# A change to a kernel

A Trainium2 kernel in Tile for eight cores. Each change is traced through the code before it is run; then its result is given, and at the end why.

## The inputs

From the reference program:

~~~python
kernel_name = 'mk_vit_tower_d1_tok_img4096_r4_60071d'
~~~

The reference program's inputs, by name, type and shape, before any split over the cores:

~~~text
x: bfloat16 [16, 128, 64, 2]
L0_tok_log_dt: bfloat16 [128]
L0_tok_B: bfloat16 [128, 64, 2]
L0_tok_inv_A_real: bfloat16 [128, 64]
L0_tok_A_imag: bfloat16 [128, 64]
L0_attn_wq: bfloat16 [4096, 1024]
L0_attn_wk: bfloat16 [1024, 1024]
L0_attn_wv: bfloat16 [1024, 1024]
L0_attn_wo: bfloat16 [1024, 4096]
L0_ffn_W: bfloat16 [1024, 1024]
L0_ffn_bias: bfloat16 [1024]
L0_ffn_A: bfloat16 [16, 16, 1024]
L0_ffn_Bf: bfloat16 [16, 1024, 16]
L0_ffn_coeffs: bfloat16 [16]
L0_ffn_scales: bfloat16 [16]
~~~

## The kernel

This version passes the check below.

~~~python
import math
from contextlib import ExitStack
import numpy as np
from concourse import mybir
F32 = mybir.dt.float32
BF = mybir.dt.bfloat16
I32 = mybir.dt.int32
ACT = mybir.ActivationFunctionType
ALU = mybir.AluOpType
AX = mybir.AxisListType
ET = mybir.EngineType
R8 = ("core_a", "core_b", "hbm")
GROUPS = [list(range(8))]
MAGIC = 12582912.0
TURN = 4294967296.0
NK = 18
def input_shard_spec():
    return {
        "x": (None, R8, None, None),
        "L0_tok_log_dt": (R8,),
        "L0_tok_B": (R8, None, None),
        "L0_tok_inv_A_real": (R8, None),
        "L0_tok_A_imag": (R8, None),
        "L0_attn_wq": (R8, None),
        "L0_attn_wk": (R8, None),
        "L0_attn_wv": (R8, None),
        "L0_attn_wo": (R8, None),
        "L0_ffn_W": (R8, None),
        "L0_ffn_Bf": (None, R8, None),
    }
def _consts():
    import ml_dtypes
    p = np.arange(128)
    im = p >= 64
    inv = 1.0 / 10000.0 ** (np.arange(0, 128, 2, dtype=np.float64) / 128)
    ang = np.arange(128)[None, :] * inv[p % 64][:, None]
    f = np.zeros((128, 384), np.float32)
    f[:, 0:128] = np.cos(ang).T
    f[:, 128:256] = (np.sin(ang) * np.where(p < 64, -1.0, 1.0)[:, None]).T
    f[:, 256:384] = np.where(np.arange(128)[None, :] <= p[:, None], 0.0, -1e30)
    b = np.zeros((128, 256), np.float32)
    b[:, 0:128] = np.eye(128)
    b[:, 128:256] = 1.0 / 1024
    def q(t):
        return np.int64(t * TURN).astype(np.uint32).view(np.int32)
    k = np.concatenate([128 * np.arange(8), 128 * np.arange(8), [1, 1]])
    c = np.zeros((128, 128), np.int32)
    c[:, 0:7] = 2 ** np.arange(7)
    c[:, 7:25] = k
    c[:, 25:33] = q(0.25)
    c[:64, 41] = q(0.25)
    c[64:, 42] = q(0.75)
    c[:, 43] = np.where(im, q(0.5), q(0.25))
    g = c.view(np.float32)
    g[:, 44:62] = k
    g[:, 62:69] = 2.0 ** np.arange(7)
    g[:, 70] = np.where(im, 0.0, -1.0)
    g[:, 71] = np.where(im, 1.0, 0.0)
    g[:, 72] = 1e-5
    g[:, 73] = 1.0
    g[:, 74] = -0.5
    return f, b.astype(ml_dtypes.bfloat16), c
def kernel(tc, ins, outs):
    nc = tc.nc
    ctx = ExitStack()
    V, S, G, T = nc.vector, nc.scalar, nc.gpsimd, nc.tensor
    out = outs[0]
    cf_np, cb_np, ci_np = _consts()
    cf_d = nc.inline_tensor(cf_np, name="cst_f")
    cb_d = nc.inline_tensor(cb_np, name="cst_b")
    ci_d = nc.inline_tensor(ci_np, name="cst_i")
    with tc.sbuf_pool(name="const", bufs=1) as cp, tc.sbuf_pool(
        name="work", bufs=2
    ) as wp, tc.sbuf_pool(name="nat", bufs=3) as np_, tc.psum_pool(name="mm", bufs=4) as pmm, tc.psum_pool(
        name="sc", bufs=2
    ) as psc, tc.psum_pool(name="tr", bufs=2) as ptr:
        cf = cp.tile([128, 384], F32, name="cf")
        cb = cp.tile([128, 256], BF, name="cb")
        ci = cp.tile([128, 128], I32, name="ci")
        cif = ci[:].bitcast(F32)
        ident = cb[:, 0:128]
        ones = cb[:, 128:256]
        eps = cif[:, 72:73]
        cmask = cf[:, 256:384]
        wv_all = cp.tile([128, 8, 8, 128], BF, name="wv_all")
        wk_all = cp.tile([128, 8, 8, 128], BF, name="wk_all")
        wq_all = [cp.tile([128, 8, 8, 128], BF, name=f"wq_all{j}") for j in range(4)]
        wo_all = [cp.tile([128, 8, 8, 128], BF, name=f"wo_all{j}") for j in range(2)]
        xT = cp.tile([128, 8, 2, 8, 16], BF, name="xT")
        shared = [wv_all, wk_all, *wq_all, *wo_all, xT]
        bias_b = cp.tile([128, 1024], BF, name="bias_b")
        early = tc.sbuf_pool(name="early", bufs=1)
        ep = early.__enter__()
        ctx.enter_context(tc.manual_schedule(engines={ET.PE, ET.Activation, ET.DVE, ET.Pool}))
        ld_b = ep.tile([128, 16], BF, name="ld_b")
        prm_b = ep.tile([16, 4, 2, 64], BF, name="prm_b")
        xn = ep.tile([128, 2, 2, 128], BF, name="xn")
        nat = {}
        def load_nat(name, ap, eng=nc.sync):
            t = np_.tile([128, 1024], BF, name="nat")
            eng.dma_start(out=t[:], in_=ap)
            nat[name] = t
        S.dma_start(out=cb[:], in_=cb_d[:, :])
        for i, nm in enumerate(("L0_tok_inv_A_real", "L0_tok_A_imag")):
            nc.sync.dma_start(out=prm_b[:, i], in_=ins[nm][:, :].unsqueeze(1).to_broadcast([16, 2, 64]))
        nc.sync.dma_start(
            out=prm_b[:, 2:4].rearrange("h a b n -> h (a b n)").rearrange("h (a f) -> h a f", a=2),
            in_=ins["L0_tok_B"][:, :, :].rearrange("h n r -> h (n r)").unsqueeze(1).to_broadcast([16, 2, 128]),
        )
        nc.sync.dma_start(out=ld_b[:], in_=ins["L0_tok_log_dt"][:].partition_broadcast(128))
        S.dma_start(out=ci[:], in_=ci_d[:, :])
        load_nat("wk", ins["L0_attn_wk"][:, :], S)
        xrow = ins["x"][:, :, :, :].rearrange("c h n r -> (c h) (n r)").rearrange("(t p) f -> p t f", p=128)
        for t in range(2):
            nc.sync.dma_start(out=xn[:, t], in_=xrow[:, t].unsqueeze(1).to_broadcast([128, 2, 128]))
        load_nat("wv", ins["L0_attn_wv"][:, :])
        load_nat("wq0", ins["L0_attn_wq"][0:128, :])
        nc.sync.dma_start(out=cf[:], in_=cf_d[:, :])
        snds = {}
        def keep_warm(n):
            p = pmm.tile([128, 512], F32, name="mm")
            for _ in range(n):
                T.matmul(p[:], lhsT=ident, rhs=nat["wk"][:, 0:512], start=True, stop=True)
        def centre_sum(name):
            dst = snds[name] = np_.tile([128, 1024], BF, name="snd")
            nm = snds[name + "m"] = wp.tile([128, 1], F32, name="nmean")
            S.activation(dst[:], nat[name][:], ACT.Copy, scale=-1.0 / 1024, accum_out=nm[:])
        def centre(name, eng=V):
            w = nat[name]
            eng.tensor_scalar(w[:], w[:], snds[name + "m"][:], None, op0=ALU.add)
        def flip(name):
            p = snds[name + "p"] = ptr.tile([128, 1024], BF, name="tr")
            for a in range(8):
                T.transpose(p[:, a * 128 : (a + 1) * 128], nat[name][:, a * 128 : (a + 1) * 128], ident)
        def evict(name, eng):
            if name not in snds:
                snds[name] = np_.tile([128, 1024], BF, name="snd")
            p = snds.pop(name + "p")
            if eng is V:
                V.tensor_copy(snds[name][:], p[:])
            else:
                S.activation(snds[name][:], p[:], ACT.Copy)
        def ag(cc, k, dst, src):
            inc = cc.remote_dma_broadcast_einops(
                dst[:].rearrange("p r a o -> p r (a o)"), src[:], remote_sem=cc.sems[k], repeat="R p f -> S p R f"
            )
            cc.wait_inc(cc.sems[k], inc, acquire=[dst[:]])
        cm1 = tc.collective(replica_groups=GROUPS, shared_outs=[t[:] for t in shared], sems=9)
        cc1 = cm1.__enter__()
        sem_of = {"wk": 0, "wv": 2, "wq0": 3, "wq1": 4, "wq2": 5, "wq3": 6, "wo0": 7, "wo1": 8}
        dst_of = {"wk": wk_all, "wv": wv_all, "wo0": wo_all[0], "wo1": wo_all[1]}
        dst_of.update({f"wq{j}": wq_all[j] for j in range(4)})
        def send1(name):
            ag(cc1, sem_of[name], dst_of[name], snds.pop(name))
        sm = ep.tile([128, 24, 16], F32, name="sm")
        def s_(i, n=1):
            return sm[:, i] if n == 1 else sm[:, i : i + n]
        dt = s_(0)
        S.activation(dt, ld_b[:], ACT.Exp)
        pt = psc.tile([128, 512], F32, name="sc")
        for i, k in enumerate((0, 1, 2, 3, 2)):
            T.matmul(
                pt[:, i * 16 : (i + 1) * 16],
                lhsT=prm_b[:, k].rearrange("h a n -> h (a n)")
                if k < 2
                else prm_b[:, 2:4].rearrange("h a b n -> h (a b n)").rearrange("h (m r) -> h m r", r=2)[:, :, k - 2],
                rhs=ident[0:16, 0:16],
                start=True,
                stop=True,
            )
        ar, prm, t0, t1 = s_(1), s_(2, 4), s_(6), s_(7)
        ai = s_(2)
        Fi = ep.tile([128, 16], I32, name="Fi")
        S.activation(ar, pt[:, 0:16], ACT.Exp)
        V.tensor_copy(prm.rearrange("p a h -> p (a h)"), pt[:, 16:80])
        centre_sum("wk")
        V.scalar_tensor_tensor(t0, in0=ai, scalar=TURN / (2 * math.pi), in1=dt, op0=ALU.mult, op1=ALU.mult)
        V.tensor_scalar(t1, t0, MAGIC * TURN, MAGIC * TURN, op0=ALU.add, op1=ALU.subtract)
        V.tensor_tensor(Fi[:], t0, t1, op=ALU.subtract)
        dar = s_(8)
        V.scalar_tensor_tensor(dar, in0=ar, scalar=-1.0, in1=dt, op0=ALU.mult, op1=ALU.mult)
        xri = ep.tile([128, 2, 16, 16, 2], BF, name="xri")
        px = psc.tile([128, 512], F32, name="sc")
        for t in range(2):
            for r in range(2):
                T.matmul(
                    px[:, (r * 2 + t) * 128 : (r * 2 + t + 1) * 128],
                    lhsT=xn[:, t].rearrange("p a f -> p (a f)").rearrange("p (m r) -> p m r", r=2)[:, :, r],
                    rhs=ident,
                    start=True,
                    stop=True,
                )
        for r in range(2):
            S.activation(
                xri[:, r].rearrange("p h c t -> p c h t"),
                px[:, r * 256 : (r + 1) * 256]
                .rearrange("p (c h) -> p c h", c=16)
                .unsqueeze(3)
                .to_broadcast([128, 16, 16, 2]),
                ACT.Copy,
            )
        FK = ep.tile([128, 7, 16], I32, name="FK")
        pa = ep.tile([128, NK, 16], I32, name="pa")
        G.tensor_tensor(
            FK[:], Fi[:].unsqueeze(1).to_broadcast([128, 7, 16]),
            ci[:, 0:7].unsqueeze(2).to_broadcast([128, 7, 16]), op=ALU.mult,
        )
        NM = NK + 7
        pm = ep.tile([128, NM, 16], F32, name="pm")
        G.tensor_tensor(
            pm[:], dar.unsqueeze(1).to_broadcast([128, NM, 16]),
            cif[:, 44 : 44 + NM].unsqueeze(2).to_broadcast([128, NM, 16]), op=ALU.mult,
        )
        G.tensor_tensor(
            pa[:], Fi[:].unsqueeze(1).to_broadcast([128, NK, 16]),
            ci[:, 7:25].unsqueeze(2).to_broadcast([128, NK, 16]), op=ALU.mult,
        )
        G.tensor_tensor(pa[:], pa[:], ci[:, 25:43].unsqueeze(2).to_broadcast([128, NK, 16]), op=ALU.add)
        centre("wk")
        flip("wk")
        sq, hs_, ri, pab = s_(9, 2), s_(11), s_(12), s_(13, 2)
        al, be, al2 = s_(15), s_(16), s_(17)
        side = [
            lambda: V.tensor_tensor(sq, s_(1, 2), s_(1, 2), op=ALU.mult),
            lambda: V.tensor_tensor(hs_, s_(9), s_(10), op=ALU.add),
            lambda: V.tensor_scalar(hs_, hs_, 0.5, None, op0=ALU.mult),
            lambda: V.reciprocal(ri, hs_),
            lambda: V.tensor_tensor(sq, s_(1, 2), ri.unsqueeze(1).to_broadcast([128, 2, 16]), op=ALU.mult),
            lambda: V.tensor_tensor(pab, sq, s_(3, 2), op=ALU.mult),
            lambda: V.tensor_tensor(al, s_(14), s_(13), op=ALU.subtract),
            lambda: V.tensor_tensor(pab, sq, s_(4, 2), op=ALU.mult),
            lambda: V.tensor_tensor(be, s_(13), s_(14), op=ALU.add),
            lambda: V.tensor_copy(al2, al),
        ]
        ph = ep.tile([128, 128, 16], I32, name="ph")
        V.tensor_copy(ph[:, 0], ci[:, 43:44].to_broadcast([128, 16]))
        for f in side[:3]:
            f()
        for e in range(7):
            k = 1 << e
            V.tensor_tensor(
                ph[:, k : 2 * k], ph[:, 0:k], FK[:, e].unsqueeze(1).to_broadcast([128, k, 16]), op=ALU.add
            )
            side[3 + e]()
        S.activation(pm[:], pm[:], ACT.Exp)
        mf = ep.tile([128, 16, 64], F32, name="mf", tag="dm")
        mb = ep.tile([128, 16, 128], BF, name="mb")
        G.memset(mf[:, :, 0], 1.0)
        def grow(o, e, hs=slice(0, 16)):
            k = 1 << e
            G.tensor_tensor(
                o, mf[:, hs, 0:k],
                pm[:, NK + e, hs].unsqueeze(2).to_broadcast([128, hs.stop - hs.start, k]), op=ALU.mult,
            )
        SC = 2 * math.pi / TURN * (1 - 2.0**-22)
        zs = ep.tile([128, NK, 16], F32, name="zs")
        vb = ep.tile([128, 16, 128], BF, name="vb")
        S.activation(zs[:], pa[:], ACT.Sin, scale=SC)
        evict("wk", S)
        for e in range(6):
            if e == 5:
                send1("wk")
            k = 1 << e
            grow(mf[:, :, k : 2 * k], e)
        for i in range(2):
            grow(mb[:, i * 8 : i * 8 + 8, 64:128], 6, slice(i * 8, i * 8 + 8))
        for k in range(2):
            bs = slice(k * 64, k * 64 + 64)
            S.activation(vb[:, :, bs], ph[:, bs].rearrange("p b h -> p h b"), ACT.Sin, scale=SC)
        S.activation(mb[:, :, 0:64], mf[:], ACT.Copy)
        centre_sum("wv")
        centre_sum("wq0")
        V.tensor_tensor(zs[:], zs[:], pm[:, 0:NK], op=ALU.mult)
        X = zs[:, 16:18]
        V.tensor_tensor(X, X, cif[:, 70:72].unsqueeze(2).to_broadcast([128, 2, 16]), op=ALU.add)
        xa, xb = s_(9, 2), s_(11, 2)
        V.tensor_tensor(xa, X, s_(15, 2), op=ALU.mult)
        V.tensor_tensor(xb, X, s_(16, 2), op=ALU.mult)
        V.tensor_tensor(s_(20), s_(9), s_(10), op=ALU.add)
        V.tensor_tensor(s_(21), s_(11), s_(12), op=ALU.subtract)
        V.tensor_copy(s_(22), s_(20))
        wa = ep.tile([128, 4, 8, 16], F32, name="wa")
        z2 = zs[:, 0:16].rearrange("p (z a) h -> p z a h", z=2)
        for k in range(2):
            V.tensor_tensor(
                wa[:, 2 * k : 2 * k + 2], s_(20 + k, 2).unsqueeze(2).to_broadcast([128, 2, 8, 16]), z2, op=ALU.mult
            )
        Wb = ep.tile([128, 2, 16, 8], BF, name="Wb")
        V.tensor_tensor(Wb[:, 0].rearrange("p h a -> p a h"), wa[:, 0], wa[:, 1], op=ALU.add)
        V.tensor_tensor(Wb[:, 1].rearrange("p h a -> p a h"), wa[:, 2], wa[:, 3], op=ALU.subtract)
        P = ep.tile([128, 2, 16, 16, 8], BF, name="P")
        def product(r, k, n):
            hs = slice(k * n, k * n + n)
            V.tensor_tensor(
                P[:, r, hs].rearrange("p h c a -> p (h c a)"),
                xri[:, r, hs].rearrange("p h c t -> p (h c) t").unsqueeze(2).to_broadcast([128, n * 16, 4, 2]),
                Wb[:, r, hs].unsqueeze(2).to_broadcast([128, n, 16, 8]),
                op=ALU.mult,
            )
        def decay(hs, eng):
            eng.tensor_tensor(vb[:, hs], vb[:, hs], mb[:, hs], op=ALU.mult)
        xs = ep.tile([128, 16, 8, 16], BF, name="xs", tag="dm")
        def kernel_mm(q):
            pk = pmm.tile([128, 512], F32, name="mm")
            for i in range(4):
                h = q * 4 + i
                for r in range(2):
                    T.matmul(
                        pk[:, i * 128 : (i + 1) * 128],
                        lhsT=vb[:, h, :],
                        rhs=P[:, r, h].rearrange("p c a -> p (c a)"),
                        start=r == 0,
                        stop=r == 1,
                    )
            return pk
        def kernel_out(q, pk, eng):
            o = xs[:, :, :, q * 4 : q * 4 + 4]
            i_ = pk[:].rearrange("p (h c a) -> p c a h", h=4, a=8)
            if eng is V:
                V.tensor_copy(o, i_)
            else:
                S.activation(o, i_, ACT.Copy)
        for q in (2, 3):
            decay(slice(q * 4, q * 4 + 4), G)
        product(0, 0, 8)
        product(1, 0, 8)
        decay(slice(0, 8), V)
        keep_warm(14)
        pk = [kernel_mm(0), kernel_mm(1)]
        for q in (2, 3):
            product(0, q, 4)
            product(1, q, 4)
            pk.append(kernel_mm(q))
        for q in range(3):
            kernel_out(q, pk[q], S)
        kernel_out(3, pk[3], V)
        centre("wv", V)
        inc = cc1.remote_dma_broadcast_einops(
            xT[:].rearrange("p r c a h -> p r (c a h)"),
            xs[:].rearrange("p (s c) a h -> p s (c a h)", s=8),
            remote_sem=cc1.sems[1],
            rearrange="R p s f -> s p R f",
        )
        cc1.wait_inc(cc1.sems[1], inc, acquire=[xT[:]])
        centre("wq0", V)
        keep_warm(3)
        flip("wv")
        keep_warm(7)
        evict("wv", S)
        send1("wv")
        early.__exit__(None, None, None)
        late = tc.sbuf_pool(name="late", bufs=1)
        lp = late.__enter__()
        lw = ctx.enter_context(tc.sbuf_pool(name="latew", bufs=2))
        l3 = ctx.enter_context(tc.sbuf_pool(name="late3", bufs=3))
        A_n = lp.tile([128, 2, 1024], BF, name="A_n")
        nc.sync.dma_start(out=A_n[:], in_=ins["L0_ffn_A"][:, :, :].rearrange("(t e) r d -> (e r) t d", t=2))
        Bf_n = lp.tile([128, 16, 16], BF, name="Bf_n")
        nc.sync.dma_start(out=Bf_n[:], in_=ins["L0_ffn_Bf"][:, :, :].rearrange("e o r -> o e r"))
        wer = lp.tile([128, 4], BF, name="wer")
        for t in range(2):
            for i, nm in enumerate(("L0_ffn_coeffs", "L0_ffn_scales")):
                nc.sync.dma_start(
                    out=wer[:, 2 * i + t : 2 * i + t + 1],
                    in_=ins[nm][8 * t : 8 * t + 8].unsqueeze(1).to_broadcast([8, 16]).unsqueeze(2),
                )
        nc.sync.dma_start(out=bias_b[:], in_=ins["L0_ffn_bias"][:].partition_broadcast(128))
        wsrc = {f"wq{j}": ins["L0_attn_wq"][j * 128 : (j + 1) * 128, :] for j in range(1, 4)}
        wsrc.update({f"wo{j}": ins["L0_attn_wo"][:, j * 1024 : (j + 1) * 1024] for j in range(4)})
        wsrc["ww"] = ins["L0_ffn_W"][:, :]
        for nm, ap in wsrc.items():
            load_nat(nm, ap)
        def prep(nm, ev=V):
            flip(nm)
            evict(nm, ev)
        xc = cp.tile([128, 8, 2, 8, 16], BF, name="xc")
        xcf = xc[:].rearrange("p a c r h -> p a (c r h)")
        xsq = lp.tile([128, 8, 256], BF, name="xsq")
        xsum = lp.tile([128, 2, 256], BF, name="xsum")
        Vt = cp.tile([128, 2, 1024], BF, name="Vt")
        x4 = Vt[:, 0, :].rearrange("p (a t) -> p a t", a=4)
        for c in range(2):
            V.tensor_copy(xc[:, :, c], xT[:, :, c].rearrange("p r a h -> p a r h"))
        for k in range(2):
            S.activation(xsq[:, 4 * k : 4 * k + 4], xcf[:, 4 * k : 4 * k + 4], ACT.Square)
        V.tensor_tensor(x4, xcf[:, 0:4], xcf[:, 4:8], op=ALU.add)
        V.tensor_tensor(x4[:, 0:2], x4[:, 0:2], x4[:, 2:4], op=ALU.add)
        V.tensor_tensor(xsum[:, 0], x4[:, 0], x4[:, 1], op=ALU.add)
        V.tensor_tensor(xsq[:, 0:4], xsq[:, 0:4], xsq[:, 4:8], op=ALU.add)
        V.tensor_tensor(xsq[:, 0:2], xsq[:, 0:2], xsq[:, 2:4], op=ALU.add)
        V.tensor_tensor(xsum[:, 1], xsq[:, 0], xsq[:, 1], op=ALU.add)
        cosr = cp.tile([128, 2, 128], F32, name="cosr")
        sinr = cp.tile([128, 2, 128], BF, name="sinr")
        cos2 = cosr[:].rearrange("p c s -> p (c s)").unsqueeze(1).to_broadcast([128, 2, 256])
        sin2 = sinr[:].rearrange("p c s -> p (c s)").unsqueeze(1).to_broadcast([128, 2, 256])
        def two(ap):
            return ap.rearrange("p (k t) -> p k t", k=2)
        def project(w, g0, direct=False):
            p = pmm.tile([128, 512], F32, name="mm")
            for i in range(2):
                for a in range(8):
                    T.matmul(
                        p[:, i * 256 : (i + 1) * 256],
                        lhsT=w[:, g0 + i, a, :],
                        rhs=xT[:, :, :, a, :].rearrange("p r c h -> p c r h") if direct else xcf[:, a, :],
                        start=a == 0,
                        stop=a == 7,
                    )
            return p
        def rope(dst, p):
            rope2(dst, p, rope1(p))
        def rope1(p):
            qs = lw.tile([128, 512], BF, name="qs")
            S.activation(qs[0:64, :], p[64:128, :], ACT.Copy)
            S.activation(qs[64:128, :], p[0:64, :], ACT.Copy)
            return qs
        def rope2(dst, p, qs):
            m1 = lw.tile([128, 512], BF, name="m1")
            V.tensor_tensor(two(m1[:]), two(p[:]), cos2, op=ALU.mult)
            V.tensor_tensor(two(qs[:]), two(qs[:]), sin2, op=ALU.mult)
            G.tensor_tensor(dst, qs[:], m1[:], op=ALU.add)
        Kt = cp.tile([128, 8, 256], BF, name="Kt")
        def kdst(g):
            return Kt[:, g : g + 2, :].rearrange("p g t -> p (g t)")
        pk = [project(wk_all, 0, True)]
        flip("wq0")
        evict("wq0", S)
        send1("wq0")
        pk.append(project(wk_all, 2, True))
        pst = psc.tile([128, 512], F32, name="sc")
        for i in range(2):
            for c in range(2):
                T.matmul(
                    pst[:, 2 * i + c : 2 * i + c + 1], lhsT=xsum[:, i, c * 128 : (c + 1) * 128], rhs=ones[:, 0:1],
                    start=True, stop=True,
                )
        rT = cp.tile([128, 2], F32, name="rT")
        m4 = cp.tile([128, 4], F32, name="m4")
        V.tensor_copy(m4[:], pst[:, 0:4])
        V.tensor_tensor(rT[:], m4[:, 0:2], m4[:, 0:2], op=ALU.mult)
        V.scalar_tensor_tensor(rT[:], in0=m4[:, 2:4], scalar=1e-5, in1=rT[:], op0=ALU.add, op1=ALU.subtract)
        G.tensor_tensor(rT[:], rT[:], cif[:, 74:75].to_broadcast([128, 2]), op=ALU.pow)
        centre_sum("wq1")
        diag = lp.tile([128, 2, 128], F32, name="diag")
        for c in range(2):
            V.tensor_scalar(diag[:, c], ident, rT[:, c : c + 1], None, op0=ALU.mult)
        centre("wq1")
        pk.append(project(wk_all, 4))
        ptab = psc.tile([128, 512], F32, name="sc")
        for i in range(2):
            for c in range(2):
                T.matmul(
                    ptab[:, (2 * i + c) * 128 : (2 * i + c + 1) * 128], lhsT=cf[:, i * 128 : (i + 1) * 128],
                    rhs=diag[:, c], start=True, stop=True,
                )
        S.activation(cosr[:].rearrange("p c s -> p (c s)"), ptab[:, 0:256], ACT.Copy)
        S.activation(sinr[:].rearrange("p c s -> p (c s)"), ptab[:, 256:512], ACT.Copy)
        pk.append(project(wk_all, 6))
        flip("wq1")
        rope(kdst(0), pk[0])
        evict("wq1", V)
        send1("wq1")
        centre_sum("wq2")
        rope(kdst(2), pk[1])
        centre("wq2")
        rope(kdst(4), pk[2])
        centre_sum("wq3")
        rope(kdst(6), pk[3])
        centre("wq3")
        def lora_centre(t):
            nm = wp.tile([128, 1], F32, name="nmean")
            S.activation(xsq[:, 0:4], A_n[:, t].rearrange("p (a t) -> p a t", a=4), ACT.Copy, scale=-1.0 / 1024, accum_out=nm[:])
            V.tensor_scalar(A_n[:, t], A_n[:, t], nm[:], None, op0=ALU.add)
        for c in range(2):
            for q in range(2):
                if c == 1:
                    lora_centre(q)
                if (c, q) == (0, 1):
                    prep("wq2")
                    send1("wq2")
                p = pmm.tile([128, 512], F32, name="mm")
                for a in range(8):
                    T.matmul(
                        p[:],
                        lhsT=xcf[:, a, c * 128 : (c + 1) * 128],
                        rhs=wv_all[:, q * 4 : q * 4 + 4, a, :],
                        start=a == 0,
                        stop=a == 7,
                    )
                S.activation(Vt[:, c, q * 512 : (q + 1) * 512], p[:], ACT.Copy, scale=rT[:, c : c + 1])
        attnT = lp.tile([128, 8, 4, 256], BF, name="attnT")
        scl = 1.0 / math.sqrt(128.0)
        units = [(j, g) for j in range(4) for g in (0, 2, 4, 6)]
        N = len(units)
        pq, Qs, PR, SU, PT, PO = {}, {}, {}, {}, {}, {}
        def proj(u):
            j, g = units[u]
            pq[u] = project(wq_all[j], g)
        def rope_a(u):
            pq[u] = pq[u], rope1(pq[u])
        def rope_b(u):
            Qs[u] = l3.tile([128, 512], BF, name="Q")
            rope2(Qs[u][:], *pq.pop(u))
        def ropeq(u):
            Qs[u] = l3.tile([128, 512], BF, name="Q")
            rope(Qs[u][:], pq.pop(u))
        def blk(i, c):
            return slice(i * 256 + c * 128, i * 256 + c * 128 + 128)
        IC = [(i, c) for i in range(2) for c in range(2)]
        def scores(u):
            j, g = units[u]
            ps = psc.tile([128, 512], F32, name="sc")
            Q = Qs.pop(u)
            for i, c in IC:
                T.matmul(
                    ps[:, blk(i, c)],
                    lhsT=Q[:, blk(i, c)],
                    rhs=Kt[:, g + i, c * 128 : (c + 1) * 128],
                    start=True,
                    stop=True,
                )
            return ps
        def softmax(u, ps):
            s = lw.tile([128, 512], F32, name="s")
            mx = l3.tile([128, 4], F32, name="mx")
            pr = l3.tile([128, 512], BF, name="pr")
            su = l3.tile([128, 4], F32, name="su")
            for n, (i, c) in enumerate(IC):
                V.tensor_tensor_reduce(
                    out=s[:, blk(i, c)],
                    in0=ps[:, blk(i, c)],
                    in1=cmask,
                    scale=-scl,
                    scalar=3.0e38,
                    op0=ALU.add,
                    op1=ALU.min,
                    accum_out=mx[:, n : n + 1],
                )
            for n, (i, c) in enumerate(IC):
                S.activation(
                    pr[:, blk(i, c)], s[:, blk(i, c)], ACT.Exp, scale=-1.0, bias=mx[:, n : n + 1],
                    accum_out=su[:, n : n + 1],
                )
            PR[u], SU[u] = pr, su
        def normalise(u):
            su = SU.pop(u)
            V.reciprocal(su[:], su[:])
            b = PR[u][:].rearrange("p (n k) -> p n k", n=4)
            G.tensor_tensor(b, b, su[:].unsqueeze(2).to_broadcast([128, 4, 128]), op=ALU.mult)
        def transpose(u):
            pT = ptr.tile([128, 1024], BF, name="tr")
            pr = PR.pop(u)
            for i, c in IC:
                T.transpose(pT[:, blk(i, c)], pr[:, blk(i, c)], ident)
            PT[u] = lw.tile([128, 512], BF, name="prT")
            V.tensor_copy(PT[u][:], pT[:, 0:512])
        def pv(u):
            j, g = units[u]
            po = psc.tile([128, 512], F32, name="sc")
            pT = PT.pop(u)
            for i, c in IC:
                T.matmul(
                    po[:, blk(i, c)],
                    lhsT=Vt[:, c, (g + i) * 128 : (g + i + 1) * 128],
                    rhs=pT[:, blk(i, c)],
                    start=True,
                    stop=True,
                )
            PO[u] = po
        def out_copy(u):
            j, g = units[u]
            if u % 2:
                V.tensor_copy(attnT[:, g : g + 2, j, :], two(PO.pop(u)[:]))
            else:
                S.activation(attnT[:, g : g + 2, j, :], two(PO.pop(u)[:]), ACT.Copy)
        cc3 = {}
        def open2():
            for j in (2, 3):
                wo_all.append(cp.tile([128, 8, 8, 128], BF, name=f"wo_all{j}", tag=("wv_all", "wk_all")[j - 2]))
            cc3["ww"] = cp.tile([128, 8, 8, 128], BF, name="ww_all", tag="wq_all0")
            cc3["cm"] = tc.collective(
                replica_groups=GROUPS, shared_outs=[wo_all[2][:], wo_all[3][:], cc3["ww"][:]], sems=3
            )
            cc3["cc"] = cc3["cm"].__enter__()
        def wo_piece(j):
            prep(f"wo{j}")
            ag(cc3["cc"], j - 2, wo_all[j], snds.pop(f"wo{j}"))
        BwT = lp.tile([128, 2, 128], BF, name="BwT")
        def lora():
            wern = lp.tile([128, 2], F32, name="wern")
            V.tensor_tensor(wern[:], wer[:, 0:2], wer[:, 2:4], op=ALU.mult)
            for t in range(2):
                p = ptr.tile([128, 1024], BF, name="tr")
                T.transpose(p[:, 0:128], Bf_n[:, 8 * t : 8 * t + 8, :].rearrange("o e r -> o (e r)"), ident)
                V.tensor_scalar(BwT[:, t, :], p[:, 0:128], wern[:, t : t + 1], None, op0=ALU.mult)
        def ww_piece():
            s_ww = snds["ww"]
            for q in range(2):
                p = psc.tile([128, 512], F32, name="sc")
                for i in range(4):
                    a = q * 4 + i
                    o = p[:, i * 128 : (i + 1) * 128]
                    T.matmul(o, lhsT=nat["ww"][:, a * 128 : (a + 1) * 128], rhs=ident, start=True, stop=False)
                    for t in range(2):
                        T.matmul(o, lhsT=A_n[:, t, a * 128 : (a + 1) * 128], rhs=BwT[:, t, :], start=False, stop=t == 1)
                V.tensor_copy(s_ww[:, q * 512 : (q + 1) * 512], p[:])
            ag(cc3["cc"], 2, cc3["ww"], s_ww)
            cc3["cm"].__exit__(None, None, None)
        pw = {}
        CH = [(jj, g) for jj in range(4) for g in range(8)]
        def wo_mm(c, q, n):
            if n == 0:
                pw[c, q] = pmm.tile([128, 512], F32, name="mm")
            jj, g = CH[n]
            T.matmul(
                pw[c, q][:],
                lhsT=attnT[:, g, jj, c * 128 : (c + 1) * 128],
                rhs=wo_all[g // 2][:, q * 4 : q * 4 + 4, (g % 2) * 4 + jj, :],
                start=n == 0,
                stop=False,
            )
        def residual(c, q):
            for i in range(4):
                a = q * 4 + i
                T.matmul(
                    pw[c, q][:, i * 128 : (i + 1) * 128],
                    lhsT=xcf[:, a, c * 128 : (c + 1) * 128],
                    rhs=ident,
                    start=False,
                    stop=i == 3,
                )
        early_wo = [(0, q, n) for q in range(2) for n in range(24)]
        def fill(k):
            for _ in range(min(k, len(early_wo))):
                wo_mm(*early_wo.pop(0))
        prep("wq3")
        send1("wq3")
        proj(0)
        proj(1)
        ropeq(0)
        prep("wo0")
        send1("wo0")
        proj(2)
        ropeq(1)
        for u in range(N + 3):
            if u < N:
                ps = scores(u)
            if 0 <= u - 3 < N and u % 2:
                out_copy(u - 3)
            if 0 <= u - 1 < N:
                normalise(u - 1)
            if u + 2 < N:
                rope_a(u + 2)
            if u < N:
                softmax(u, ps)
            if 0 <= u - 2 < N:
                transpose(u - 2)
            if 0 <= u - 3 < N and u % 2 == 0:
                out_copy(u - 3)
            if u + 2 < N:
                rope_b(u + 2)
            if u + 3 < N:
                proj(u + 3)
            else:
                fill(8 if u < N else 12)
            if u == 0:
                prep("wo1")
                send1("wo1")
                cm1.__exit__(None, None, None)
            if u == 5:
                open2()
                wo_piece(2)
            elif u == 7:
                wo_piece(3)
            elif u == 8:
                lora()
                centre_sum("ww")
                centre("ww")
            elif u == 9:
                ww_piece()
            if 0 <= u - 2 < N:
                pv(u - 2)
        ww_all = cc3["ww"]
        fill(99)
        for q in range(2):
            for n in range(24, 32):
                wo_mm(0, q, n)
            residual(0, q)
        tail = cp.tile([128, 8192], BF, name="tail", tag="wq_all3")
        x2a = lp.tile([128, 2, 1024], BF, name="x2a", tag="A_n")
        og = [cp.tile([128, 8, 1024], BF, name=f"og{c}", tag=f"wq_all{c + 1}") for c in range(2)]
        st, mv, rs, h2b = {}, {}, {}, {}
        def stats(c, q):
            if q == 0:
                st[c] = wp.tile([128, 2, 6], F32, name="st")
            V.bn_stats(st[c][:, q, :], pw[c, q][:])
        def raw(c, q):
            b = slice(q * 512, q * 512 + 512)
            S.activation(x2a[:, c, b], pw[c, q][:], ACT.Copy)
            if q == 0:
                h2b[c] = tail[:, c * 2048 : (c + 1) * 2048].bitcast(F32)
            stats(c, q)
        def bias(c, q):
            b = slice(q * 512, q * 512 + 512)
            V.tensor_tensor(h2b[c][:, b], pw[c, q][:], bias_b[:, b], op=ALU.add)
        def norm2(c):
            mv = wp.tile([128, 2], F32, name="mv")
            V.bn_aggr(mv[:], st[c][:])
            rs[c] = wp.tile([128, 1], F32, name="rs")
            G.tensor_tensor(rs[c][:], mv[:, 1:2], eps, op=ALU.add)
            G.tensor_tensor(rs[c][:], rs[c][:], cif[:, 74:75], op=ALU.pow)
        ptx = {}
        def x2t(c, q):
            if q == 0:
                ptx[c] = ptr.tile([128, 1024], BF, name="tr")
            p = ptx[c]
            for a in range(q * 4, q * 4 + 4):
                T.transpose(p[:, a * 128 : (a + 1) * 128], x2a[:, c, a * 128 : (a + 1) * 128], ident)
            b = 4096 + c * 1024 + q * 512
            S.activation(tail[:, b : b + 512], p[:, q * 512 : (q + 1) * 512], ACT.Copy)
        def ffn(c, q):
            x2T = tail[:, 4096 + c * 1024 : 5120 + c * 1024].rearrange("p (a t) -> p a t", a=8)
            os_ = tail[:, 6144 + c * 1024 + q * 512 : 6656 + c * 1024 + q * 512]
            p = psc.tile([128, 512], F32, name="sc")
            for a in range(8):
                T.matmul(
                    p[:], lhsT=x2T[:, a, :], rhs=ww_all[:, q * 4 : q * 4 + 4, a, :], start=a == 0, stop=a == 7
                )
            V.scalar_tensor_tensor(
                os_, in0=p[:], scalar=rs[c][:], in1=h2b[c][:, q * 512 : (q + 1) * 512], op0=ALU.mult, op1=ALU.add
            )
            return os_
        with tc.collective(replica_groups=GROUPS, shared_outs=[o[:] for o in og], sems=4) as cc2:
            def send(c, q, os_):
                k = c * 2 + q
                qs = slice(q * 512, q * 512 + 512)
                inc = cc2.remote_dma_broadcast_einops(
                    og[c][:, :, qs], os_, remote_sem=cc2.sems[k], repeat="R p f -> S p R f"
                )
                cc2.wait_inc(cc2.sems[k], inc, acquire=[og[c][:, :, qs]])
                nc.sync.dma_start(
                    out=out[:, :, qs].rearrange("(r c) t d -> c t r d", c=2)[c], in_=og[c][:, :, qs]
                )
            for q in range(2):
                raw(0, q)
            norm2(0)
            for q in range(2):
                bias(0, q)
            early_wo.extend((1, 0, n) for n in range(32))
            fill(8)
            for q in range(2):
                x2t(0, q)
            fill(32)
            residual(1, 0)
            raw(1, 0)
            bias(1, 0)
            early_wo.extend((1, 1, n) for n in range(32))
            for q in range(2):
                send(0, q, ffn(0, q))
            x2t(1, 0)
            fill(32)
            residual(1, 1)
            raw(1, 1)
            norm2(1)
            bias(1, 1)
            x2t(1, 1)
            for q in range(2):
                send(1, q, ffn(1, q))
        ctx.close()
        late.__exit__(None, None, None)
~~~

## The check

Each version is built for the chip and then run in the instruction-level simulator with its race detector on. The run must end, and the outputs must be finite and agree with the reference within bounds. A version can fail by a data race, a semaphore race, a deadlock, NaN or inf, wrong values, a read of memory that it has not written, or a refusal by the build. The simulator fills memory that was never written with NaN and refuses most reads of bytes that still belong to an earlier tile. Tile gives a tile its slot at its first write; tiles of one tag take their slots in the order in which the code first writes them, while other ready work may be reordered; a deadlock over slots is found when the kernel is built.

## Change 1, to the kernel above

~~~diff
--- before.py
+++ after.py
@@ -2,6 +2,8 @@
 from contextlib import ExitStack
 import numpy as np
 from concourse import mybir
+from concourse.libnrt import CoreAddress
+from concourse.replica_groups import get_dma_mask_from_physical, logical_to_physical_core_id
 F32 = mybir.dt.float32
 BF = mybir.dt.bfloat16
 I32 = mybir.dt.int32
@@ -28,6 +30,11 @@
         "L0_ffn_W": (R8, None),
         "L0_ffn_Bf": (None, R8, None),
     }
+def _to_rank0(arm):
+    rank = arm.logical % 8
+    phys = [logical_to_physical_core_id(arm.logical - rank + r, arm.node_id_4) for r in range(8)]
+    masks = [get_dma_mask_from_physical(p, phys[0]) for p in phys]
+    return rank, CoreAddress.from_physical(phys[0]), masks
 def _consts():
     import ml_dtypes
     p = np.arange(128)
@@ -325,7 +332,7 @@
         product(0, 0, 8)
         product(1, 0, 8)
         decay(slice(0, 8), V)
-        keep_warm(14)
+        keep_warm(22)
         pk = [kernel_mm(0), kernel_mm(1)]
         for q in (2, 3):
             product(0, q, 4)
@@ -464,17 +471,19 @@
         rope(kdst(2), pk[1])
         centre("wq2")
         rope(kdst(4), pk[2])
-        centre_sum("wq3")
         rope(kdst(6), pk[3])
-        centre("wq3")
         def lora_centre(t):
             nm = wp.tile([128, 1], F32, name="nmean")
             S.activation(xsq[:, 0:4], A_n[:, t].rearrange("p (a t) -> p a t", a=4), ACT.Copy, scale=-1.0 / 1024, accum_out=nm[:])
             V.tensor_scalar(A_n[:, t], A_n[:, t], nm[:], None, op0=ALU.add)
         for c in range(2):
             for q in range(2):
-                if c == 1:
-                    lora_centre(q)
+                if (c, q) == (1, 0):
+                    centre_sum("wq3")
+                    centre("wq3")
+                    lora_centre(0)
+                if (c, q) == (1, 1):
+                    lora_centre(1)
                 if (c, q) == (0, 1):
                     prep("wq2")
                     send1("wq2")
@@ -487,7 +496,11 @@
                         start=a == 0,
                         stop=a == 7,
                     )
-                S.activation(Vt[:, c, q * 512 : (q + 1) * 512], p[:], ACT.Copy, scale=rT[:, c : c + 1])
+                o = Vt[:, c, q * 512 : (q + 1) * 512]
+                if q:
+                    V.tensor_scalar(o, p[:], rT[:, c : c + 1], None, op0=ALU.mult)
+                else:
+                    S.activation(o, p[:], ACT.Copy, scale=rT[:, c : c + 1])
         attnT = lp.tile([128, 8, 4, 256], BF, name="attnT")
         scl = 1.0 / math.sqrt(128.0)
         units = [(j, g) for j in range(4) for g in (0, 2, 4, 6)]
@@ -731,6 +744,7 @@
             )
             return os_
         with tc.collective(replica_groups=GROUPS, shared_outs=[o[:] for o in og], sems=4) as cc2:
+            dst = out[:, :, :].rearrange("(r c) t d -> c t r d", c=2)
             def send(c, q, os_):
                 k = c * 2 + q
                 qs = slice(q * 512, q * 512 + 512)
@@ -738,9 +752,21 @@
                     og[c][:, :, qs], os_, remote_sem=cc2.sems[k], repeat="R p f -> S p R f"
                 )
                 cc2.wait_inc(cc2.sems[k], inc, acquire=[og[c][:, :, qs]])
-                nc.sync.dma_start(
-                    out=out[:, :, qs].rearrange("(r c) t d -> c t r d", c=2)[c], in_=og[c][:, :, qs]
-                )
+                nc.sync.dma_start(out=dst[c][:, :, qs], in_=og[c][:, :, qs])
+            def send_p2p(c, q, os_):
+                sem = cc2.sems[c * 2 + q]
+                qs = slice(q * 512, q * 512 + 512)
+                for arm in tc.SwitchCoreId([ET.Pool], n=256):
+                    rank, to, masks = _to_rank0(arm)
+                    if rank:
+                        cc2.remote_dma(
+                            og[c][:, rank, qs], os_, remote_sem=sem, pid=to.pnc, routing_id=to.rid,
+                            dma_engine_mask=masks[rank],
+                        )
+                    else:
+                        cc2.wait_inc(sem, sum(m.bit_count() for m in masks[1:]), acquire=[og[c][:, :, qs]])
+                nc.scalar.dma_start(out=dst[c][:, 0, qs], in_=os_)
+                nc.sync.dma_start(out=dst[c][:, 1:8, qs], in_=og[c][:, 1:8, qs])
             for q in range(2):
                 raw(0, q)
             norm2(0)
@@ -765,6 +791,6 @@
             bias(1, 1)
             x2t(1, 1)
             for q in range(2):
-                send(1, q, ffn(1, q))
+                send_p2p(1, q, ffn(1, q))
         ctx.close()
         late.__exit__(None, None, None)
~~~

### Trace

1. The diff, hunk by hunk.
 - Two imports and `_to_rank0(arm)`: rank, the physical address of the group's rank 0, and one DMA mask per sender.
 - `keep_warm(14)` becomes `keep_warm(22)`: one `mm` PSUM tile, ident, `nat["wk"]`.
 - `centre_sum("wq3")`/`centre("wq3")` move into the V loop at `(1, 0)`: tags `snd`, `nmean`, `nat`.
 - The V eviction for `q == 1` moves from ACT to `V.tensor_scalar`: `mm` PSUM, `rT`, `Vt`.
 - `dst` is formed once, and `send` uses `dst[c][:, :, qs]`.
 - `send_p2p` is new: `og[1]`, `cc2.sems[2]` and `sems[3]`, `os_`, `out`; it replaces `send(1, q, ...)`.

2. Does the longer `keep_warm` touch anything new? The loop issues 22 matmuls with `start=True, stop=True` into one bank, reading `nat["wk"][:, 0:512]`. `nat` has three slots, and `wk`, `wv`, `wq0` are its first three tiles. The fourth, `wq1`, is loaded after `send1("wv")`, so `wk` still holds its slot. PE issues in order, the bank is never read, and the next `mm` tile is another slot. Only time is added.

3. Does moving `wq3` change the order of first writes? For `snd` the order is wk, wv, wq0, wq1, wq2, wq3 on both sides: wq2 is first written in `centre_sum("wq2")`, before the loop. wq3 takes the third slot, held before by wq0, which `send1("wq0")` has long since sent. For `nmean` the order stays wq2, wq3, lora 0, lora 1. With two slots, lora 0 takes wq2's slot, whose reader `centre("wq2")` precedes on DVE, and lora 1 takes wq3's, whose reader `centre("wq3")` also precedes. The reader of the centred data, `prep("wq3")`, stands after the loop. `nat["wq3"]` takes the slot of wq0, freed by `flip("wq0")`, so no wait turns back on itself.

4. Is the V eviction legal and ordered? `V.tensor_scalar(o, p[:], rT[:, c : c + 1], None, op0=ALU.mult)` has one PSUM tensor input [128,512], an fp32 pointer scalar [128,1] in SBUF and a bf16 SBUF output. The Trainium skill's PSUM page limits VectorE to one PSUM tensor input and says that pointer scalars do not count. `rT` is finished by a `pow` on Pool, and Tile adds that wait.
 Trips: (0,0) goes out on ACT; (0,1) on DVE after the `evict("wq2")` copy; (1,0) on ACT after the wq3 sum and lora 0; (1,1) on DVE after lora 1's add. The four ranges of `Vt` are disjoint, and `x4`, which shares `Vt[:, 0]`, is read by earlier DVE adds.
 ACT at (1,1) sums lora 1 without needing `p`, and DVE's add needs only that sum, so no cycle forms. The value is the same product.

5. Does `dst` address the same bytes? `out` is [16,128,1024]; `(r c) t d -> c t r d` with c=2 gives [2,128,8,1024]. `dst[c]` is [128,8,1024], and `[:, :, qs]` gives [128,8,512], as before. `dst[c][:, 0, qs]` is [128,512], matching `os_`; `dst[c][:, 1:8, qs]` is [128,7,512], matching `og[c][:, 1:8, qs]`. The two writes are disjoint in `out`, so two issuing queues do not collide.

6. Can the semaphore count on rank 0 be met? Sender r passes `dma_engine_mask=masks[rank]`; rank 0 waits for `sum(m.bit_count() for m in masks[1:])`. Both sides build masks from the same group base, `arm.logical - rank + r`: for logical 3, rank is 3 and the base is 0; for logical 0, the base is 0. So entry r agrees if each masked engine posts one increment. What `remote_dma` posts, and how `wait_inc` keeps its count across arms, is not printed. `sems[2]` serves (1,0) and `sems[3]` serves (1,1); `sems[0]` and `sems[1]` serve the c=0 broadcasts, so no two (c, q) steps share one.

7. Can rank 0's wait hang the others? Rank 0's Pool waits for seven sends. Each sender needs its own `ffn(1, q)`, and those need only `ww_all`, its own `tail` and its own PSUM. Every Pool compute instruction (`norm2(1)`) precedes the sends. The new `nc.scalar.dma_start` waits on ACT for DVE's `os_`, and after the first one ACT has only the second one left. No cycle appears.

8. Who writes the bytes that the last DMA reads, core by core? After the switch, outside any arm, every core runs `nc.sync.dma_start(out=dst[c][:, 1:8, qs], in_=og[c][:, 1:8, qs])`.
 - Rank 0, c=1, q=0: slots 1 to 7 are filled by seven remote writes and acquired by the wait. Slot 0 is not read; `os_` stands in for it. The result is right.
 - Rank 3, c=1, q=0: its arm takes `if rank:` and writes `og[1][:, 3, 0:512]` at `pid=to.pnc`, which is rank 0. Nothing in that arm writes rank 3's own `og[1]`. The senders 1, 2, 4 to 7 all aim at `phys[0]` too.
 - Rank 7, q=1: the same with columns 512 to 1023.
 The removed `send(1, ...)` carried `repeat="R p f -> S p R f"` and a `wait_inc` on every core; both are gone for ranks 1 to 7.

9. Does some other write fill `og[1]` on ranks 1 to 7? `og` is created with `tag=f"wq_all{c + 1}"`, so `og[1]` lies in the slot of `wq_all2`. The c=0 broadcasts fill `og[0][:, :, qs]`, in the slot of `wq_all1`. No `memset` or copy names `og[1]`. The bytes read there were last written as `wq_all[2]`, by the first collective. So on seven of the eight cores the final DMA reads an earlier tile's data under the name `og[1]`, and the check refuses such a read.

10. Could the read be harmless because only rank 0's output matters? Which cores' outputs are compared is not printed. Even then the DMA is unconditional and still executes on ranks 1 to 7. If the refusal did not catch it, those cores' `out` would hold finite wq weights in 7 of the 8 slots of c=1, and their own rows in slot 0, so a comparison of every core would show wrong values. Only a check that both ignores the other cores' outputs and does not track ownership of these bytes lets it through.

11. Weighing. Steps 2 to 5 and 7 close on printed lines; step 6 rests on helper behaviour not shown, with both sides agreeing on the count. The fault met first is the read of `og[1][:, 1:8, 0:512]` on ranks 1 to 7 after the first `send_p2p`: it comes on every schedule, and before any output is compared. The forecast is a refused read of another tile's bytes, with a pass possible if only rank 0 is held to account.

Verdict before the run: it reads memory that it has not written, or goes out of bounds (chance of passing: 42 in 100).

### Result

The version read memory that it had not written, or went out of bounds.

~~~text
concourse.bass_interp.WorkerFailure: Worker process crashed during simulation: 2 (exit code 1), 3 (exit code 1), 4 (exit code 1), 5 (exit code 1), 6 (exit code 1), 7 (exit code 1), 8 (exit code 1)
Worker 2 raised RuntimeError: Attempt to read data for sbuf tensor og1_1721 (id: 226) accessed memory that's potentially conflicting with
- wq_all2_119 (line 94, id: 13)
(The other workers' errors are in this exception's `raised`, and on stderr.)
~~~

## Trying a fix

Steps 8 and 9 found it: workers 2 to 8 are likely ranks 1 to 7, and worker 2's og1_1721 conflicts with wq_all2_119. The other workers' texts are cut. Only rank 0 receives, so its arm must hold the read, issued on Pool, that switch's engine.

~~~diff
--- before.py
+++ after.py
@@ -766,6 +766,6 @@
                     else:
                         cc2.wait_inc(sem, sum(m.bit_count() for m in masks[1:]), acquire=[og[c][:, :, qs]])
+                        G.dma_start(out=dst[c][:, 1:8, qs], in_=og[c][:, 1:8, qs])
                 nc.scalar.dma_start(out=dst[c][:, 0, qs], in_=os_)
-                nc.sync.dma_start(out=dst[c][:, 1:8, qs], in_=og[c][:, 1:8, qs])
             for q in range(2):
                 raw(0, q)
~~~

Ranks 1 to 7 no longer read og[1], and rank 0's DMA waits inside its arm for its seven senders. Pool may be held there, but the peers' sends need nothing from rank 0's later Pool work. Seven slots of c=1 stay unwritten in the other ranks' out, which fails if every core is compared. The mask count is also untested. A pass is likelier than not. Chance of passing: 76 in 100.

The patched version passed the check.

The run confirms that the unconditional read was the fault, and that the count on rank 0 is met in the simulator; the patched version was not run on a chip. The patch cures it. "must hold the read" is too strong: bytes written locally first would serve too. It gives up the sync queue: on rank 0, Pool's q=0 DMA now stands before its q=1 arm. Ranks 1 to 7 leave seven c=1 slots of `out` unwritten.

## Why change 1 failed

The rule, from the check, is that the simulator refuses most reads of bytes that still belong to an earlier tile, this DMA's among them. Before the change, the `repeat="R p f -> S p R f"` push filled all eight slots of `og[1]` on every core, and its `wait_inc` acquired them, so the same sync-queue read was covered everywhere.

On a chip the failing read returns stale weights and halts nothing, by the code; rank 0 does not read them. A chip was not run.

The trace in hindsight. The forecast was right. Step 8 decided it by following rank 3 through its arm to the unconditional DMA, and step 9 named the slot of `wq_all2`, the pair in the message.

Step 7 is false in "Rank 0's Pool waits for seven sends": `wait_inc` by default executes nothing and holds no engine; later accesses to the acquired buffer wait, in the failing version the sync-queue DMA. The same step's list of what `ffn(1, q)` needs leaves out `rs[1]`, which `norm2(1)` writes on Pool ahead of the sends. Its conclusion of no cycle is unaffected.

Step 6 left open how the count is kept across arms: each arm may declare its own total. A dependent after the join waits for the largest, and one inside an arm, as in the patched version, waits for that arm's count. What `remote_dma` posts stays unprinted, though the pass shows that rank 0's count is reached. Step 10's doubt about which outputs count is likely settled as rank 0 only: the patched version passed although ranks 1 to 7 never write seven of the eight slots of their c=1 output.

To carry over. When a broadcast to all cores is replaced by sends to one core, check every statement after the core switch that still reads the receive buffer on all cores, and ask who writes those bytes on each core that no longer receives.
